# A change to a kernel

A Trainium2 kernel in raw Bass. Each change is traced through the code before it is run; then its result is given, and at the end why.

## The inputs

The reference program's inputs, by name, type and shape:

~~~text
L0_attn_u: float32 [4, 1024, 128]
L0_attn_nu_log: float32 [64]
L0_attn_theta_log: float32 [64]
L0_attn_gamma_log: float32 [64]
L0_attn_B_re: float32 [64, 128]
L0_attn_B_im: float32 [64, 128]
L0_attn_C_re: float32 [128, 64]
L0_attn_C_im: float32 [128, 64]
L0_attn_D: float32 [128, 128]
L0_ffn_ln1_w: float32 [128]
L0_ffn_ln2_w: float32 [128]
L0_ffn_wq: float32 [128, 128]
L0_ffn_wk: float32 [128, 128]
L0_ffn_wv: float32 [128, 128]
L0_ffn_wo: float32 [128, 128]
L0_ffn_gate_w: float32 [8, 128]
L0_ffn_w1: float32 [8, 256, 128]
L0_ffn_w2: float32 [8, 128, 256]
L0_ffn_w3: float32 [8, 256, 128]
~~~

## The kernel

This version passes the check below. Parts that the changes do not touch are left out, as marked.

~~~python
from contextlib import ExitStack
import numpy as np
import concourse.bass as bass
from concourse import mybir
F32 = mybir.dt.float32
BF16 = mybir.dt.bfloat16
I32 = mybir.dt.int32
U32 = mybir.dt.uint32
ALU = mybir.AluOpType
ACT = mybir.ActivationFunctionType
AX_X = mybir.AxisListType.X
P = 128
B, L, H = 4, 1024, 128
NS = 64
NH, HD = 16, 8
NE, INTER = 8, 256
TILES = L // P
HQ = 4
NQ = NH // HQ
QUADS = B * NQ
HALF = 512
PARTS = 3
PRODUCTS = 6
CROSS = PRODUCTS * HD
MAX_PARTS = 2
ROWS = MAX_PARTS + CROSS
Q_PLACES = (slice(0, 3), slice(3, 6, 2), slice(4, 5))
K_PLACES = (slice(2, 5), slice(0, 6, 5), slice(1, 2))
ODD = 64
VW = 32
BLOCKS = B * L // HALF
EARLY = BLOCKS - 2
CAP_A, CAP_B = EARLY * HALF, 2 * HALF
TILES_A, TILES_B = 56, 24
TILES_T = TILES_A + TILES_B
RW = H + 4
SPARE = 2 * B * L
YR = 8
ROWS_A, ROWS_B = (NE - 1) * CAP_A + TILES_A * P, (NE - 1) * CAP_B + TILES_B * P
BIG = 3.0e38
# ... lines 41 to 46 stand in the diff
    step(eng.tensor_scalar(y.bitcast(I32), t.bitcast(I32), -1.0, float(0x5F3759DF), ALU.mult, ALU.add))
def rsqrt_newton(eng, step, v, y, t):
    step(eng.scalar_tensor_tensor(t, y, -0.5, y, ALU.mult, ALU.mult))
    step(eng.tensor_tensor(t, t, v, ALU.mult))
# ... lines 51 to 55 left out
def build_program(nc, x, nu2, theta2, gamma_row, b_pack, b_swap, c_re_t, c_im_t, d_t, ln1, ln2,
# ... lines 57 to 59 left out
    with ctx:
        def sb(name, shape, dt=F32):
            return ctx.enter_context(nc.sbuf_tensor(name, shape, dt))
        def sem(name):
            return ctx.enter_context(nc.semaphore(name))
        q_parts = nc.dram_tensor("q_parts", [QUADS * CROSS, HQ * L], BF16).ap()
        k_parts = nc.dram_tensor("k_parts", [QUADS * CROSS, HQ * L], BF16).ap()
# ... lines 67 to 69 left out
        ws = sb("ws", [P, 4, L])
        wk4 = sb("wk4", [P, 4, L])
        vall = sb("vall", [P, QUADS, TILES, HQ * HD])
# ... lines 73 to 77 left out
        wC = sb("wC", [P, 2, H])
# ... lines 79 to 92 left out
        trig = sb("trig", [P, 16])
        tables = att[:, :, :, :].rearrange("p b t c -> p (b t c)")
        cos_t, sin_t = tables[:, 0:L], tables[:, L:2 * L]
        sgn_sin = tables[:, 2 * L:3 * L]
# ... lines 97 to 99 left out
        bu_back, state_back, x_cos, x_sin = (wk4[:, i, :] for i in range(4))
# ... lines 101 to 111 left out
        qpack = packs[:, 0:2 * L].bitcast(BF16).rearrange("p (s f a n) -> p s f a n", s=2, f=2, a=HQ // 2)
        kpack = packs[:, 2 * L:4 * L].bitcast(BF16).rearrange("p (s a l) -> p s a l", s=2, a=HQ // 2)
        vpad = sb("vpad", [P, 2, TILES, HQ, VW])
# ... lines 115 to 121 left out
        ones = sb("ones", [P, P])
        earlier = sb("earlier", [P, NE * NE])
# ... lines 124 to 140 left out
        a_T3, a_out, h_sq = (front[:, i * HALF:(i + 1) * HALF] for i in range(1, 4))
        h_rows = front[:, 4 * HALF:4 * HALF + 4 * RW].rearrange("p (k c) -> p k c", k=4)
        h_T = front[:, 4 * HALF + 4 * RW:5 * HALF + 4 * RW]
        sorted_rows = vall[:, :, :, :].rearrange("p n t c -> p (n t c)")
        x_nat = sorted_rows[:, 0:12 * RW].rearrange("p (g k c) -> p g k c", g=3, k=4)
        y_nat = wk4[:, :, :].rearrange("p a (b n) -> p (a b) n", n=HALF)
# ... lines 147 to 151 left out
        same = sorted_rows[:, LAST + 4 * RW + 72:LAST + 4 * RW + 84].rearrange("p (g k) -> p g k", g=3)
# ... lines 153 to 155 left out
        past = front[:, 5 * HALF + 4 * RW:5 * HALF + 4 * RW + TILES_A * NE].rearrange("p (n e) -> p n e", e=NE)
        skipped = h_sq[:, 0:TILES_A * NE].rearrange("p (n e) -> p n e", e=NE)
        place_f = front[:, 7 * HALF:7 * HALF + 4 * TILES_A].rearrange("p (k n) -> p k n", k=4)
        row_of = front[:, 7 * HALF + 4 * TILES_A:7 * HALF + 4 * TILES_A + TILES_T]
        table = front[:, 8 * HALF - 2 * TILES_T:8 * HALF].bitcast(I32).rearrange("p (k n) -> p k n", k=2)
# ... lines 161 to 163 left out
        gact = flat_ws[:, L:L + 2 * INTER].rearrange("p (b n) -> p b n", b=2)
        w_tile = flat_ws[:, L + 2 * INTER:L + 8 * INTER].rearrange("p (b n) -> p b n", b=3)
        hid = flat_ws[:, L + 8 * INTER:L + 12 * INTER].rearrange("p (b n) -> p b n", b=4)
# ... lines 167 to 169 left out
        x_in = [sem("x_in%d" % b) for b in range(B)]
        angle_in, wb_in, w_in, wl_in = sem("angle_in"), sem("wb_in"), sem("w_in"), sem("wl_in")
        rest_ready = sem("rest_ready")
        means, squares = sem("means"), sem("squares")
# ... lines 174 to 180 stand in the diff
        b_scaled = sem("b_scaled")
        u_turned, bu_done, y_done, a_turned, qk_done, v_done = (
            sem(n) for n in ("u_turned", "bu_done", "y_done", "a_turned", "qk_done", "v_done"))
        uT_saved, aT_saved = sem("uT_saved"), sem("aT_saved")
# ... lines 185 to 187 left out
        hi_ready = sem("hi_ready")
        rest_left = sem("rest_left")
        mid_ready, lo_ready = sem("mid_ready"), sem("lo_ready")
        v_saved = sem("v_saved")
# ... lines 192 to 197 stand in the diff
        row_full, row_free = sem("row_full"), sem("row_free")
        col_full, col_free = sem("col_full"), sem("col_free")
        pv_done = sem("pv_done")
        m_split, m_placed = sem("m_split"), sem("m_placed")
# ... lines 202 to 226 left out
        UNITS = 2 * TILES * HQ
        JOB = UNITS // 2
# ... lines 229 to 235 left out
        ROW_ITEMS = PAIRS + 2
# ... lines 237 to 278 left out
        def row_unit(p, opening):
            half, pair, qt, par = p // 16, p % 16 // 8, p % 8 // 2, p % 2
# ... lines 281 to 297 left out
        scale = float(np.float32(1.0) / np.sqrt(np.float32(HD)))
        @block.sync
        def _(sp):
# ... lines 301 to 303 left out
            for dst, src in ((wC[0:NS, 0, :], c_re_t), (wC[NS:P, 0, :], c_im_t),
# ... lines 305 to 307 left out
                sp.dma_start(dst, src).then_inc(w_in, 16)
# ... lines 309 to 311 left out
            for k in range(4):
                sp.dma_start(every[:, FILL * k:FILL * k + FILL, :],
                              prob[:, 0:2, :].rearrange("p a n -> p (a n)")[:, 0:4 * RW].unsqueeze(1)
                              .to_broadcast([P, FILL, 4 * RW])).then_inc(zero_out, 16)
            for dst, src in ((w13[:, 0], w1_t), (w13[:, 1], w3_t), (w2[:, :], w2_t)):
                sp.dma_start(dst, src).then_inc(wl_in, 16)
            def save_parts(b):
                for part, ready in enumerate((hi_ready, mid_ready, lo_ready)):
                    for w, (dram, places) in enumerate(((q_parts, Q_PLACES), (k_parts, K_PLACES))):
                        sp.wait_ge(ready, b * 2 + w + 1)
                        for j in range(NQ):
                            rows = dram[(b * NQ + j) * CROSS:(b * NQ + j + 1) * CROSS, :]
                            to = rows.rearrange("(o d) (h l) -> (d h) o l", o=PRODUCTS, h=HQ)[:, places[part], :]
                            sp.dma_start(to, parts[32 * j:32 * j + 32, w, part, :].unsqueeze(1)
                                         .to_broadcast([32, PARTS - part, L])).then_inc(parts_out, 16)
            def load_k(n, slot):
                for par in range(2):
                    r = par * ODD + MAX_PARTS
                    sp.dma_start(
                        kpack[r:r + CROSS, slot, :, :],
                        k_parts[bass.ds(n * CROSS, CROSS), :]
                        .rearrange("r (a b l) -> r a b l", b=2, l=L)[:, :, par, :]).then_inc(pack_in[slot], 16)
            def load_q(n, slot, half):
                for par in range(2):
# ... lines 336 to 340 left out
                    ).then_inc(pack_in[slot], 16)
            def place_maxima(slot, half):
                for par in range(2):
                    r = par * ODD
                    sp.dma_start(
                        qpack[r:r + MAX_PARTS, slot, half, :, :].rearrange("p a q -> p (a q)"),
                        mtr[16 * par:16 * par + 16, :]).then_inc(m_placed, 16)
# ... lines 348 to 359 left out
            def sp_quad(q):
                slot = q % 2
# ... lines 362 to 386 left out
            def load_y(t):
                if t >= 4:
                    sp.wait_ge(added, t - 3)
                sp.dma_start(y_two[:, t % 4 * 4:t % 4 * 4 + 4, :, :],
                             by_token[t * 2 * HALF:(t + 1) * 2 * HALF, :]
                             .rearrange("(k p s) h -> p k s h", k=4, s=2)).then_inc(y_in[t % 4], 16)
            def store(t):
                sp.wait_ge(added, t + 1)
                sp.dma_start(out[t * HALF:(t + 1) * HALF, :].rearrange("(t p) h -> p t h", p=P),
# ... lines 396 to 421 left out
            for t in range(EARLY, BLOCKS):
                store(t)
            sp.wait_ge(stored, 16 * BLOCKS)
# ... lines 425 to 430 stand in the diff
            gp.iota(iota8[:, :], pattern=[[1, NE]], base=0, channel_multiplier=0,
                    allow_small_or_imprecise_dtypes=True).then_inc(consts, 1)
            gp.iota(lane[:, :], pattern=[[1, 1]], base=0, channel_multiplier=1,
                    allow_small_or_imprecise_dtypes=True).then_inc(consts, 1)
            gp.iota(token[:, :], pattern=[[2 * P, 4]], base=0, channel_multiplier=2,
                    allow_small_or_imprecise_dtypes=True).then_inc(consts, 1)
            gp.memset(ident[:, :], 0.0).then_inc(consts, 1)
            gp.memset(ones[:, :], 1.0).then_inc(consts, 1)
            gp.memset(power[:, :], -0.5).then_inc(consts, 1)
            gp.iota(iota_t[:, :], pattern=[[1, TILES_A]], base=0, channel_multiplier=0,
                    allow_small_or_imprecise_dtypes=True).then_inc(consts, 1)
            gp.iota(ebase[:, 0, :], pattern=[[CAP_A, NE]], base=0, channel_multiplier=0,
                    allow_small_or_imprecise_dtypes=True).then_inc(consts, 1)
            gp.iota(ebase[:, 1, :], pattern=[[CAP_B, NE]], base=ROWS_A, channel_multiplier=0,
                    allow_small_or_imprecise_dtypes=True).then_inc(consts, 1)
            gp.wait_ge(consts, 9)
            gp.affine_select(out=ident[:, :], in_=ident[:, :], compare_op=ALU.not_equal, fill=1.0,
                             base=0, pattern=[[-1, P]], channel_multiplier=1).then_inc(consts, 1)
            gp.affine_select(out=tri[:, :], in_=ones[:, :], compare_op=ALU.is_gt, fill=0.0,
                             base=0, pattern=[[1, P]], channel_multiplier=-1).then_inc(consts, 1)
            gp.affine_select(out=earlier[:, :].rearrange("p (e f) -> p e f", e=NE),
                             in_=ones[:, 0:NE * NE].rearrange("p (e f) -> p e f", e=NE), compare_op=ALU.is_gt,
                             fill=0.0, base=0, pattern=[[-1, NE], [1, NE]], channel_multiplier=0).then_inc(consts, 1)
            gp.tensor_copy(run[:, 4, :], ebase[:, 0, :]).then_inc(consts, 1)
            def clear_maxima(slot):
                for par in range(2):
                    r = par * ODD
# ... lines 458 to 474 stand in the diff
                               ).then_inc(vpad_in, 1)
            def normalise(dst, src, mean, rstd, n, done, by):
                gp.tensor_tensor(dst, src, mean.to_broadcast([P, TILES, H]), ALU.subtract).then_inc(pool_centred, 1)
                gp.wait_ge(pool_centred, n + 1)
                gp.tensor_tensor(dst, dst, rstd.to_broadcast([P, TILES, H]), ALU.mult).then_inc(done, by)
            def tiles(buf, b):
                return buf[:, bass.ds(b * TILES, TILES), :]
            def keep_z(b, n):
                gp.wait_ge(a_ready, b * TILES + TILES)
                normalise(tiles(zres, b), tiles(xacc, b), mv[:, b % 2, :, 0:1],
                          roots[:, b % 2, 2 * TILES:3 * TILES].unsqueeze(2), n, z_kept, 1)
                gp.wait_ge(z_kept, B)
            def lower_parts(b):
                for w in range(2):
# ... lines 489 to 491 left out
                    gp.tensor_tensor(parts[:, w, 2, :], rest[:, w, :], parts[:, w, 1, :],
                                     ALU.subtract).then_inc(lo_ready, 1)
            steps = [0]
            def step(ins):
                ins.then_inc(gp_self, 1)
                steps[0] += 1
                gp.wait_ge(gp_self, steps[0])
            def later_roots():
                some = slice(2 * TILES, B * TILES)
# ... lines 501 to 503 left out
                step(gp.tensor_tensor(y, v, power[:, 0:1].to_broadcast([P, 2 * TILES]), ALU.pow))
# ... lines 505 to 511 left out
                ins.then_inc(rest_ready, 1)
            later_roots()
            for b in range(B - 1):
                lower_parts(b)
# ... lines 516 to 522 stand in the diff
                slot = q % 2
                gp.wait_ge(col_full, col_pos(UNITS - 1, q) + 1)
                gp.wait_ge(vpad_in, q + 2)
                gp.sem_inc(passed, 1)
                clear_maxima(slot)
                gp.wait_ge(q_clear, 2 * q + 6)
                gp.wait_ge(pv_done, (q + 1) * UNITS + RING)
                fill_values(q + 2, slot)
            four = lambda a: a.rearrange("p (t h) -> p t h", t=4)
            var, rstd, tmp = small[:, 5, 0:4], small[:, 6, 0:4], small[:, 7, 0:4]
            def fold(step, dst, src, part, op):
                step(gp.tensor_tensor(part[:, :, 0:4], src[:, :, 0:4], src[:, :, 4:8], op))
                step(gp.tensor_tensor(part[:, :, 0:2], part[:, :, 0:2], part[:, :, 2:4], op))
                step(gp.tensor_tensor(dst, part[:, :, 0], part[:, :, 1], op))
            def sum_h(t):
                h = zres[:, bass.ds(t * 4, 4), :]
                step(gp.tensor_tensor(h, h, four(a_out), ALU.add))
                gp.sem_inc(h_read, 1)
# ... lines 541 to 546 left out
                gp.sem_inc(passed, 1)
                step(gp.tensor_scalar(var, rstd, 1.0 / H, EPS, ALU.mult, ALU.add))
                step(gp.tensor_tensor(rstd, var, power[:, :], ALU.pow))
            def norm_h(t):
                for _ in range(2):
                    step(gp.tensor_tensor(tmp, rstd, rstd, ALU.mult))
                    step(gp.tensor_tensor(tmp, tmp, var, ALU.mult))
                    gp.sem_inc(passed, 1)
# ... lines 555 to 558 left out
                gp.tensor_tensor(rows_for(t)[:, :, 0:H], zres[:, bass.ds(t * 4, 4), :],
                                 rstd.unsqueeze(2).to_broadcast([P, 4, H]), ALU.mult).then_inc(f_norm, 1)
                gp.wait_ge(f_norm, t + 1)
            def pick_two(t):
# ... lines 563 to 571 left out
                gp.sem_inc(passed, 1)
                step(gp.tensor_scalar(by_row(equal), by_row(above), 0.0, None, ALU.is_equal))
                gp.sem_inc(passed, 1)
# ... lines 575 to 582 left out
                gp.sem_inc(passed, 1)
# ... lines 584 to 591 left out
            def place_tokens(t, ranks_saved):
                rows = rows_for(t)
                gp.wait_ge(f_tanh, t + 1)
                gp.sem_inc(passed, 1)
# ... lines 596 to 598 left out
                gp.sem_inc(passed, 1)
# ... lines 600 to 607 left out
                gp.sem_inc(passed, 1)
# ... lines 609 to 611 left out
                gp.sem_inc(passed, 1)
                step(gp.tensor_scalar(token[:, :], token[:, :], float(2 * HALF), None, ALU.add))
                gp.sem_inc(passed, 1)
# ... lines 615 to 618 left out
            def make_table():
# ... lines 620 to 641 left out
                gp.tensor_tensor(row_of[:, 0:n], row, lane[:, :].to_broadcast([P, n]), ALU.add).then_inc(f_tab, 1)
                gp.tensor_copy(table[:, 0, 0:n], expert).then_inc(f_tab, 1)
                gp.tensor_copy(table[:, 1, 0:n], row).then_inc(f_tab, 1)
# ... lines 645 to 696 left out
        def _(act):
            for dst, src in ((nu[:, :], nu2), (th[:, :], theta2)):
                act.dma_start(dst, src).then_inc(angle_in, 16)
            for dst, src in ((gam[:, :], gamma_row.to_broadcast([P, P])), (wB[:, 0, :], b_pack), (wB[:, 1, :], b_swap)):
                act.dma_start(dst, src).then_inc(wb_in, 16)
            act.wait_ge(angle_in, 16 * 2)
            act.activation(th[:, :], th[:, :], ACT.Exp).then_inc(lam_ready, 1)
            act.activation(nu[:, :], nu[:, :], ACT.Exp).then_inc(act_self, 1)
            act.wait_ge(act_self, 1)
            act.activation(lam[:, :], nu[:, :], ACT.Exp, scale=-1.0).then_inc(lam_ready, 1)
# ... lines 707 to 718 stand in the diff
            steps = [0]
            def normalise(dst, src, t0, negative_mean, rstd, done):
                for t in range(TILES):
                    ins = act.activation(dst(t), src[:, t0 + t, :], ACT.Identity, bias=negative_mean[:, t:t + 1])
# ... lines 723 to 725 left out
                for t in range(TILES):
                    ins = act.activation(dst(t), dst(t), ACT.Copy, scale=rstd[:, t:t + 1])
                ins.then_inc(*done)
            def norm_u(b):
                if b == 2:
                    act.wait_ge(rest_ready, 1)
                some = slice(b * TILES, b * TILES + TILES)
                normalise(lambda t: u_nat[:, t * H:(t + 1) * H], xacc, b * TILES, rx[:, 2, some], rx[:, 1, some],
                          (u_ready, TILES))
            def later_squares():
                unused = vall[:, :, :, :].rearrange("p n t c -> p (n t c)")
                spare = lambda n: unused[:, n * H:(n + 1) * H]
                for t in range(2 * TILES, B * TILES):
                    if t % TILES == 0:
                        act.wait_ge(x_in[t // TILES], 16)
                    ins = act.activation(spare(t - 2 * TILES), xacc[:, t, :], ACT.Identity, scale=-1.0 / H,
                                         accum_out=rx[:, 2, t:t + 1])
                ins.then_inc(means, 1)
                act.wait_ge(means, 1)
                for t in range(2 * TILES, B * TILES):
                    ins = act.activation(spare(t), xacc[:, t, :], ACT.Square, bias=rx[:, 2, t:t + 1],
                                         accum_out=rx[:, 0, t:t + 1])
                ins.then_inc(squares, 1)
                act.wait_ge(squares, 1)
            def norm_a(b):
                act.wait_ge(roots_ready, b + 1)
                for t in range(4, TILES):
                    act.activation(a_nat[:, t * H:(t + 1) * H], xacc[:, b * TILES + t, :], ACT.Identity,
                                   bias=off_za[:, b % 2, 1, t:t + 1],
                                   scale=roots[:, b % 2, 3 * TILES + t:3 * TILES + t + 1]).then_inc(a_ready, 1)
            def keep_z(b):
                act.wait_ge(z_offset, b + 1)
                for t in range(b * TILES, (b + 1) * TILES):
                    j = t % TILES
                    ins = act.activation(zres[:, t, :], xacc[:, t, :], ACT.Identity, bias=off_za[:, b % 2, 0, j:j + 1],
                                         scale=roots[:, b % 2, 2 * TILES + j:2 * TILES + j + 1])
                ins.then_inc(z_kept, 1)
            def save_v(b, first):
                act.wait_ge(v_done, b + 1)
                for half in range(2):
                    for j in range(NQ):
                        ins = act.activation(
                            vall[:, bass.ds(b * NQ + j, 1), half * 4:half * 4 + 4, :].rearrange("p a t c -> p (a t) c"),
                            ps[:, first + half, :].rearrange("p (t c) -> p t c", t=4)[:, :, 32 * j:32 * j + 32], ACT.Copy)
                ins.then_inc(v_saved, 1)
            def act_batch(b):
# ... lines 772 to 776 left out
                act.activation(a_T, bank(0, 2), ACT.Copy, scale=ln1c[:, 0:1]).then_inc(aT_saved, 1)
# ... lines 778 to 781 left out
                for w in range(2):
                    act.wait_ge(qk_done, b * 2 + (w + 1))
                    act.activation(parts[:, w, 0, :], bank(2 if last else 2 + 2 * w, 2), ACT.Copy,
# ... lines 785 to 797 stand in the diff
                act_batch(b)
            def col_copy(name, q, k):
                pos = item_pos(name, q, k)
                act.wait_ge(col_full, pos + 1)
                src = ps[:, col_bank(pos), :]
                if name in ("m_own", "m_next"):
                    ins = act.activation(mtr[:, :], src[0:HQ * 4 * MAX_PARTS, 0:P], ACT.Copy)
                elif name == "turn_a":
                    ins = act.activation(a_T3, src, ACT.Copy)
                elif name == "project":
                    act.wait_ge(h_read, k + 1)
                    ins = act.activation(a_out, src, ACT.Copy)
                elif name == "turn_h":
                    ins = act.activation(h_T, src, ACT.Copy, scale=ln2c[:, 0:1])
                elif name == "logits":
                    ins = act.activation(logit[:, :, :].rearrange("p t e -> p (t e)"), src[:, 0:4 * NE], ACT.Copy)
                else:
                    n = ("prefix", "totals").index(name)
                    ins = act.activation(ranks[:, n, :, :].rearrange("p t e -> p (t e)"), src[:, 0:4 * NE], ACT.Copy)
                ins.then_inc(col_free, 1)
            def save_o(units, half):
                act.wait_ge(pv_done, units + ((half + 1) * JOB + RING))
                act.activation(oT[:, :], bank(PV_BANK), ACT.Copy).then_inc(o_saved, 1)
            def shares(k):
                act.wait_ge(f_gap, k + 1)
                act.activation(tanh[:, :], gap[:, :], ACT.Tanh, scale=0.5).then_inc(f_tanh, 1)
# ... lines 824 to 835 left out
            def save_x(group):
# ... lines 837 to 839 left out
                act.activation(x_T[:, group % 2, :], bank(X_BANK), ACT.Copy, scale=ln2c[:, 0:1]).then_inc(x_saved, 1)
# ... lines 841 to 868 left out
            act.activation(mtr[:, :], ps[0:HQ * 4 * MAX_PARTS, col_bank(0), 0:P], ACT.Copy).then_inc(col_free, 1)
# ... lines 870 to 875 left out
            def save_y(j):
# ... lines 877 to 881 left out
                act.activation(y_nat[:, group % YR, j % 4 * H:(j % 4 + 1) * H],
                               ps[:, y_bank(j), 0:H], ACT.Copy,
                               scale=share[:, group, j % 4:j % 4 + 1]).then_inc(y_saved, 1)
            def late_copy(name, t):
                act.wait_ge(fr_full, LATE_POS[name, t] + 1)
                src = bank(FRONT_BANK)
                if name == "turn_a":
                    ins = act.activation(a_T3, src, ACT.Copy)
                elif name == "turn_h":
                    ins = act.activation(h_T, src, ACT.Copy, scale=ln2c[:, 0:1])
                elif name == "logits":
                    ins = act.activation(logit[:, :, :].rearrange("p t e -> p (t e)"), src[:, 0:4 * NE], ACT.Copy)
                else:
                    ins = act.activation(ranks[:, :, :, :].rearrange("p n t e -> p (n t e)"), src[:, 0:8 * NE], ACT.Copy)
# ... lines 896 to 909 left out
        def _(dve):
            count = [0]
            def chain(base):
                def step(ins):
                    ins.then_inc(dve_self, 1)
                    count[0] += 1
                    dve.wait_ge(dve_self, base + count[0])
# ... lines 917 to 919 left out
            def norm_u(b):
                col = lambda a, t: a[:, bass.ds(b * TILES + t, 1)]
                for t in range(TILES):
                    dve.tensor_scalar(u_nat[:, t * H:(t + 1) * H], tile(xacc, b, t), col(mvx[:, :, 0], t),
                                      col(rx[:, 1, :], t), ALU.subtract, ALU.mult).then_inc(u_ready, 1)
            step = chain(0)
            dve.sem_inc(rest_left, 2)
            dve.wait_ge(lam_ready, 1)
            step(dve.memset(trig[:, 15:16], float(np.pi / 2)))
            step(dve.tensor_scalar(trig[:, 0:1], th[:, :], float(1 / (2 * np.pi)), ROUND, ALU.mult, ALU.add))
            step(dve.tensor_scalar(trig[:, 1:2], trig[:, 0:1], ROUND, None, ALU.subtract))
# ... lines 931 to 937 stand in the diff
                some = slice(first * TILES, last * TILES)
                for t in range(first * TILES, last * TILES):
                    ins = dve.bn_stats(st6[:, t, :], xacc[:, t, :])
# ... lines 941 to 946 left out
                step(dve.tensor_scalar(rx[:, 2, some], mvx[:, some, 0], -1.0, None, ALU.mult))
            mean_and_root(0, 2)
            norm_u(0)
# ... lines 950 to 985 stand in the diff
                step(dve.tensor_tensor(state_back, bank(4, 2), sgn_sin[:, :], ALU.mult))
                dve.sem_inc(bu_read, 1)
                for half in range(2):
                    c = slice(half * HALF, (half + 1) * HALF)
                    step(dve.tensor_tensor(bu_back[:, c], bu_back[:, c], state_back[:, c], ALU.add))
                    step(dve.tensor_tensor_scan(state_back[:, c], lam[:, 0:1].to_broadcast([P, HALF]), bu_back[:, c],
                                                state_back[:, HALF - 1:HALF] if half else 0.0, ALU.mult, ALU.add))
                    dve.tensor_tensor(x_cos[:, c], state_back[:, c], cos_t[:, c], ALU.mult).then_inc(z_ready, 1)
                    dve.tensor_tensor(x_sin[:, c], state_back[:, c], sin_t[:, c], ALU.mult).then_inc(z_ready, 1)
            def norm_a(step, b):
                for half in range(2):
                    dve.wait_ge(y_done, 2 * b + half + 1)
                    xb = xacc[:, b * TILES + half * 4:b * TILES + half * 4 + 4, :].rearrange("p t h -> p (t h)")
                    step(dve.tensor_tensor(xb, bank(6 + half), xb, ALU.add))
                    if half:
                        dve.sem_inc(y_taken, 1)
                    for t in range(half * 4, half * 4 + 4):
                        ins = dve.bn_stats(st6[:, t, :], tile(xacc, b, t))
                step(ins)
                dve.sem_inc(passed, 1)
# ... lines 1006 to 1017 left out
                for t in range(4):
                    dve.tensor_scalar(a_nat[:, t * H:(t + 1) * H], tile(xacc, b, t), stats[:, t, 0:1],
                                      y[:, TILES + t:TILES + t + 1], ALU.subtract, ALU.mult).then_inc(a_ready, 1)
# ... lines 1021 to 1023 left out
            def split_part(b, w):
# ... lines 1025 to 1028 left out
                dve.scalar_tensor_tensor(rest[:, w, :], bank(first, 2), (scale, 1.0)[w],
                                         parts[:, w, 0, :], ALU.mult, ALU.subtract).then_inc(rest_left, 1)
            def maxima(p0, p1, base, opening=False):
                for p in range(p0, p1):
                    pos = pair_pos(p, opening)
                    half, pair, qt, par, first = row_unit(p, opening)
                    dve.wait_ge(row_full, base + (pos + 1))
# ... lines 1036 to 1046 left out
            def split_maxima(half, last_pair, before):
                dve.wait_ge(row_free, last_pair)
                dve.tensor_copy(mpart[:, :, 0, :, :], nmax[:, half, :, :, :]).then_inc(dve_self, 1)
                dve.wait_ge(dve_self, before + 1)
                dve.tensor_tensor(mpart[:, :, 1, :, :], nmax[:, half, :, :, :], mpart[:, :, 0, :, :],
                                  ALU.subtract).then_inc(m_split, 1)
            def finish_o(quad, half, full, o_bank, before):
                dve.wait_ge(row_full, full)
                o = bank(o_bank).rearrange("p (g c) -> p g c", c=VW)
                dve.reciprocal(rden[:, :], o[:, :, HD]).then_inc(dve_self, 1)
                dve.wait_ge(dve_self, before + 1)
                by_head = lambda a: a.rearrange("p (t h) d -> p t h d", t=4)
                dve.tensor_tensor(
                    att[:, quad // NQ, half * 4:half * 4 + 4, quad % NQ * HQ * HD:(quad % NQ + 1) * HQ * HD]
                    .rearrange("p t (h d) -> p t h d", h=HQ), by_head(o[:, :, 0:HD]),
                    by_head(rden[:, :].unsqueeze(2).to_broadcast([P, 4 * HQ, HD])), ALU.mult).then_inc(row_free, 1)
# ... lines 1063 to 1071 left out
            def dve_quad(i, slot, own, last=False):
                base = i * (2 * ROW_ITEMS) + slot * ROW_ITEMS
# ... lines 1074 to 1147 left out
            def late_front(t):
# ... lines 1149 to 1155 left out
                else:
                    dve.wait_ge(fr_full, LATE_POS["project", t] + 1)
                    step(dve.tensor_tensor(h, bank(FRONT_BANK).rearrange("p (k c) -> p k c", k=4), h, ALU.add))
                    dve.sem_inc(fr_free, 1)
# ... lines 1160 to 1190 left out
                dve.tensor_tensor(gap[:, :], top[:, :, 0], top[:, :, 1], ALU.subtract).then_inc(f_gap, 1)
# ... lines 1192 to 1241 left out
                dve.tensor_copy(table[:, 0, TILES_A:TILES_T], expert).then_inc(late_tab, 1)
                dve.tensor_copy(table[:, 1, TILES_A:TILES_T], row).then_inc(late_tab, 1)
# ... lines 1244 to 1279 left out
                count[0] += 1
        @block.tensor
        def _(pe):
            pe.sem_inc(pv_done, RING)
# ... lines 1284 to 1290 stand in the diff
            def turn_u(b):
                pe.wait_ge(u_ready, b * TILES + TILES)
                for t in range(TILES):
                    ins = pe.transpose(bank(0, 2)[:, t * P:(t + 1) * P], u_nat[:, t * H:(t + 1) * H], ident[:, :])
                ins.then_inc(u_turned, 1)
            def product_bu(b):
                pe.wait_ge(uT_saved, b + 1)
                pe.wait_ge(rest_left, b * 2)
                for i in range(2):
                    for half in range(2):
                        ins = pe.matmul(bank(2 + 2 * i + half), wB[:, i, :], u_T[b % 2][:, half * 512:(half + 1) * 512],
                                        start=True, stop=True)
                ins.then_inc(bu_done, 1)
            def product_y(b):
                for t in range(TILES):
                    if t % 4 == 0:
                        pe.wait_ge(z_ready, b * 4 + t // 2 + 2)
                    c = slice(t * P, (t + 1) * P)
                    o = bank(6, 2)[:, c]
                    for k, (lhs, rhs) in enumerate(((x_cos, wC[:, 0, :]), (x_sin, wC[:, 1, :]), (u_T[b % 2], wD[:, :]))):
# ... lines 1311 to 1314 left out
            def score_row(p, kh, slot, base, opening=False):
                half, pair, qt, par, first = row_unit(p, opening)
                r = par * ODD
                if kh == 0 and (not opening or p >= 2):
                    pe.wait_ge(row_free, base + (pair_pos(p, opening) - 1))
                ins = pe.matmul(bank(first + kh), qpack[r:r + ROWS, slot, half, pair, qt * P:(qt + 1) * P],
                                kpack[r:r + ROWS, slot, pair, kh * HALF:(kh + 1) * HALF], start=True, stop=True)
# ... lines 1322 to 1331 left out
            def project_half(w, o, half):
                return pe.matmul(bank(o + half), w[:, :], a_T[:, half * 512:(half + 1) * 512], start=True, stop=True)
            def project_v(t0, t1, first=0):
                for t in range(t0, t1):
                    c = slice(t * P, (t + 1) * P)
# ... lines 1337 to 1358 left out
                    project_v(0, TILES).then_inc(v_done, 1)
                    pe.wait_ge(v_saved, b + 1)
            def last_half(b):
# ... lines 1362 to 1369 stand in the diff
                turn_a(b)
                score_unit(2)
                score_unit(3)
# ... lines 1373 to 1392 left out
                score_unit(10)
                project_v(4, TILES).then_inc(v_done, 1)
                score_unit(11)
# ... lines 1396 to 1404 stand in the diff
            last_half(B - 1)
            def free_col(pos):
                if pos >= 3:
                    pe.wait_ge(col_free, pos - 2)
            def score_col(v, q):
                half, kt, head = v // JOB, v % JOB // HQ, head_of(v, q)
                pos = col_pos(v, q)
                r = head % 2 * ODD
                slot = q % 2
                free_col(pos)
                pe.matmul(bank(col_bank(pos)), kpack[r:r + ROWS, slot, head // 2, kt * P:(kt + 1) * P],
                          qpack[r:r + ROWS, slot, half, head // 2, :],
                          start=True, stop=True).then_inc(col_full, 1)
            def weigh_values(g, q):
                pe.wait_ge(col_free, col_pos(4 * g + 3, q) + 1)
                for v in range(4 * g, 4 * g + 4):
                    head = head_of(v, q)
                    kt = g % TILES
                    pe.matmul(ps[32 * head:32 * head + VW, PV_BANK, :], vpad[:, q % 2, kt, head, :],
                              prob[:, v % RING, :],
                              start=(kt == 0), stop=(kt == TILES - 1), skip_group_check=True).then_inc(pv_done, 1)
            def turn_maxima(job, pos):
                pe.wait_ge(m_split, job + 1)
                free_col(pos)
                pe.matmul(ps[0:HQ * 4 * MAX_PARTS, col_bank(pos), 0:P],
# ... lines 1430 to 1530 left out
            def group(g, q, opening=False):
                i, slot = q // 2, q % 2
# ... lines 1533 to 1537 left out
                if has_next and g == 4:
                    pe.wait_ge(pack_in[1 - slot], PACK * (i + slot + 1))
                    pe.wait_ge(q_clear, 2 * q + 4)
# ... lines 1541 to 1645 left out
~~~

## The check

Each version is built for the chip and then run in the instruction-level simulator with its race detector on. The run must end, and the outputs must be finite and agree with the reference within bounds. A version can fail by a data race, a semaphore race, a deadlock, NaN or inf, wrong values, a read of memory that it has not written, or a refusal by the build. The simulator fills memory that was never written with NaN and refuses most reads of bytes that still belong to an earlier tile.

## Change 1, to the kernel above

~~~diff
--- before.py
+++ after.py
@@ -41,6 +41,7 @@
 IC = INTER // P
 EPS = 1e-5
 ROUND = 1.5 * 2.0 ** 23
+SHORT = 1.5 * 2.0 ** 13
 TWO_PI = (6.28125, 0.0019350051879882812, 3.0199159819567e-07)
 def rsqrt_seed(eng, step, v, y, t):
     step(eng.tensor_scalar(t.bitcast(I32), v.bitcast(I32), 1, None, ALU.logical_shift_right))
@@ -174,7 +175,9 @@
         consts = sem("consts")
         dve_self = sem("dve_self")
         act_self = sem("act_self")
-        lam_ready, sin_ready = sem("lam_ready"), sem("sin_ready")
+        lam_ready, sin_ready, cos_ready = sem("lam_ready"), sem("sin_ready"), sem("cos_ready")
+        steps_in, turns_taken, angle_ready, arc = sem("steps_in"), sem("turns_taken"), sem("angle_ready"), sem("arc")
+        sines = sem("sines")
         trig_red = sem("trig_red")
         y_taken = sem("y_taken")
         bu_read, centred, pool_centred = sem("bu_read"), sem("centred"), sem("pool_centred")
@@ -192,6 +195,7 @@
         parts_out = sem("parts_out")
         pack_in = [sem("pack_in0"), sem("pack_in1")]
         pads = sem("pads")
+        padded = sem("padded")
         passed = sem("passed")
         q_clear = sem("q_clear")
         vpad_in = sem("vpad_in")
@@ -425,6 +429,9 @@
         @block.gpsimd
         def _(gp):
             blank = prob[:, 0:2, :].rearrange("p a n -> p (a n)")[:, 0:4 * RW].rearrange("p (r c) -> p r c", r=4)
+            gp.iota(x_cos, pattern=[[1, L]], base=0, channel_multiplier=0,
+                    allow_small_or_imprecise_dtypes=True).then_inc(steps_in, 1)
+            gp.memset(kpack[0:MAX_PARTS, :, :, :], 1.0).then_inc(pads, 1)
             gp.memset(blank[:, :, 0:H], 0.0).then_inc(zeros, 1)
             gp.memset(blank[:, :, H:H + 1], float(SPARE)).then_inc(zeros, 1)
             gp.memset(blank[:, :, H + 1:RW], -1.0).then_inc(zeros, 1)
@@ -458,17 +465,8 @@
                     gp.memset(qpack[r:r + MAX_PARTS, slot, :, :, :], 0.0).then_inc(q_clear, 1)
             gp.wait_ge(consts, 13)
             gp.tensor_copy(ident16[:, :], ident[:, :]).then_inc(pads, 1)
-            gp.wait_ge(pads, 1)
-            for par in range(2):
-                r = par * ODD
-                gp.memset(kpack[r:r + MAX_PARTS, :, :, :], 1.0).then_inc(pads, 1)
-            clear_maxima(0)
-            clear_maxima(1)
-            gp.wait_ge(pads, 3)
-            gp.wait_ge(q_clear, 4)
-            gp.memset(vpad[:, :, :, :, :], 0.0).then_inc(pads, 1)
-            gp.wait_ge(pads, 4)
-            gp.memset(vpad[:, :, :, :, HD:HD + 1], 1.0).then_inc(pads, 1)
+            gp.wait_ge(turns_taken, 1)
+            gp.memset(kpack[ODD:ODD + MAX_PARTS, :, :, :], 1.0).then_inc(pads, 1)
             def fill_values(n, slot):
                 gp.tensor_copy(vpad[:, slot, :, :, 0:HD],
                                vall[:, bass.ds(n, 1), :, :].rearrange("p a t (h d) -> p (a t) h d", h=HQ)
@@ -516,7 +514,7 @@
             keep_z(B - 1, 0)
             lower_parts(B - 1)
             gp.wait_ge(v_saved, B)
-            gp.wait_ge(pads, 5)
+            gp.wait_ge(pads, 3)
             fill_values(0, 0)
             fill_values(1, 1)
             def refill(q):
@@ -707,12 +705,7 @@
             act.wait_ge(wb_in, 16 * 3)
             act.activation(gam[:, :], gam[:, :], ACT.Exp).then_inc(lam_ready, 1)
             act.wait_ge(trig_red, 1)
-            act.activation(trig[:, 3:4], trig[:, 2:3], ACT.Sin, scale=0.5).then_inc(sin_ready, 1)
-            act.activation(trig[:, 5:6], trig[:, 4:5], ACT.Sin, scale=-0.5,
-                           bias=trig[:, 15:16]).then_inc(sin_ready, 1)
-            act.wait_ge(w_in, 16 * 12)
-            act.mul(wC[NS:P, 0, :], wC[NS:P, 0, :], -1.0).then_inc(b_scaled, 1)
-            act.mul(wC[:, 1, :], wC[:, 1, :], -1.0).then_inc(b_scaled, 1)
+            act.activation(trig[:, 7:8], trig[:, 2:3], ACT.Sin, scale=0.5)
             def save_u(b):
                 act.wait_ge(u_turned, b + 1)
                 act.activation(u_T[b % 2], bank(0, 2), ACT.Copy).then_inc(uT_saved, 1)
@@ -785,13 +778,47 @@
                                    scale=(scale, 1.0)[w]).then_inc(hi_ready, 1)
                 if not last:
                     keep_z(b)
+                if b == 1:
+                    clear_values()
+                if 1 <= b < B - 1:
+                    clear_maxima(b - 1)
                 if b + 3 < B:
                     norm_u(b + 3)
                 if b >= B - 2:
                     save_v(b, 0)
+            def table(half):
+                c = slice(half * HALF, (half + 1) * HALF)
+                arcs, sine, cosine = sgn_sin[:, c], x_sin[:, c], bu_back[:, c]
+                act.wait_ge(angle_ready, half + 1)
+                act.activation(arcs, state_back[:, c], ACT.Abs).then_inc(arc, 1)
+                act.activation(sine, state_back[:, c], ACT.Sin, scale=0.5).then_inc(sin_ready, 1)
+                act.wait_ge(arc, half + 1)
+                act.activation(cosine, arcs, ACT.Sin, scale=-0.5, bias=trig[:, 15:16]).then_inc(sin_ready, 1)
+                act.wait_ge(sin_ready, 2 * half + 1)
+                act.activation(cos_t[:, c], sine, ACT.Square).then_inc(sines, 1)
+                act.wait_ge(sines, half + 1)
+                act.activation(cos_t[:, c], cos_t[:, c], ACT.Identity, scale=-2.0, bias=1.0).then_inc(cos_ready, 1)
+            def clear_values():
+                act.wait_ge(consts, 5)
+                act.activation(vpad[:, :, :, :, :].rearrange("p s t h c -> p (s t h c)"),
+                               ones[:, 0:1].to_broadcast([P, 2 * TILES * HQ * VW]), ACT.Copy, scale=0.0).then_inc(padded, 1)
+                act.wait_ge(padded, 1)
+                act.activation(vpad[:, :, :, :, HD:HD + 1].rearrange("p s t h c -> p (s t h) c"),
+                               ones[:, 0:2 * TILES * HQ].unsqueeze(2), ACT.Copy).then_inc(padded, 1)
+            def clear_maxima(slot):
+                for par in range(2):
+                    r = par * ODD
+                    act.activation(qpack[r:r + MAX_PARTS, slot, :, :, :].rearrange("p f a n -> p (f a n)"),
+                                   ones[r:r + MAX_PARTS, 0:1].to_broadcast([MAX_PARTS, 2 * (HQ // 2) * HALF]),
+                                   ACT.Copy, scale=0.0).then_inc(q_clear, 1)
+            later_squares()
             save_u(0)
+            table(0)
+            table(1)
+            act.wait_ge(w_in, 16 * 12)
+            act.mul(wC[NS:P, 0, :], wC[NS:P, 0, :], -1.0).then_inc(b_scaled, 1)
+            act.mul(wC[:, 1, :], wC[:, 1, :], -1.0).then_inc(b_scaled, 1)
             norm_u(1)
-            later_squares()
             save_u(1)
             norm_u(2)
             for b in range(B):
@@ -931,7 +958,19 @@
             step(dve.scalar_tensor_tensor(trig[:, 2:3], trig[:, 1:2], -TWO_PI[0], th[:, :], ALU.mult, ALU.add))
             step(dve.scalar_tensor_tensor(trig[:, 2:3], trig[:, 1:2], -TWO_PI[1], trig[:, 2:3], ALU.mult, ALU.add))
             step(dve.scalar_tensor_tensor(trig[:, 2:3], trig[:, 1:2], -TWO_PI[2], trig[:, 2:3], ALU.mult, ALU.add))
-            dve.scalar_tensor_tensor(trig[:, 4:5], trig[:, 2:3], -1.0, trig[:, 2:3], ALU.mult, ALU.max).then_inc(trig_red, 1)
+            dve.sem_inc(trig_red, 1)
+            whole, part, turns, sign = (trig[:, i:i + 1] for i in (3, 4, 5, 6))
+            dve.memset(sign[0:NS], 2.0)
+            dve.memset(sign[NS:P], -2.0)
+            dve.tensor_scalar(turns, trig[:, 2:3], float(1 / (2 * np.pi)), None, ALU.mult)
+            step(dve.tensor_scalar(whole, trig[:, 2:3], SHORT, None, ALU.add))
+            step(dve.tensor_scalar(whole, whole, SHORT, None, ALU.subtract))
+            step(dve.scalar_tensor_tensor(part, whole, -1.0, trig[:, 2:3], ALU.mult, ALU.add))
+            time, turn, angle = x_cos, bu_back, state_back
+            dve.wait_ge(steps_in, 1)
+            step(dve.tensor_scalar(turn, time, turns, ROUND, ALU.mult, ALU.add))
+            step(dve.tensor_scalar(turn, turn, ROUND, None, ALU.subtract))
+            dve.sem_inc(turns_taken, 1)
             def mean_and_root(first, last):
                 for b in range(first, last):
                     dve.wait_ge(x_in[b], 16)
@@ -950,36 +989,20 @@
             dve.wait_ge(lam_ready, 3)
             for i in range(2):
                 dve.tensor_tensor(wB[:, i, :], wB[:, i, :], gam[:, :], ALU.mult).then_inc(b_scaled, 1)
-            dve.wait_ge(sin_ready, 2)
-            cw, sw, cx, sx, t0 = (trig[:, i:i + 1] for i in (6, 7, 8, 9, 10))
-            sh, ch = trig[:, 3:4], trig[:, 5:6]
-            step(dve.scalar_tensor_tensor(sw, sh, 2.0, ch, ALU.mult, ALU.mult))
-            step(dve.scalar_tensor_tensor(t0, sh, -2.0, sh, ALU.mult, ALU.mult))
-            step(dve.tensor_scalar(cw, t0, 1.0, None, ALU.add))
-            dve.memset(cos_t[:, 0:1], 1.0)
-            step(dve.memset(sin_t[:, 0:1], 0.0))
-            cy, sy = trig[:, 11:12], trig[:, 12:13]
-            width, level = 1, 0
-            while width < L:
-                if level % 3 == 0:
-                    step(dve.tensor_tensor(t0, cw, cw, ALU.mult))
-                    step(dve.scalar_tensor_tensor(t0, sw, sw, t0, ALU.mult, ALU.add))
-                    step(dve.tensor_scalar(t0, t0, -0.5, 1.5, ALU.mult, ALU.add))
-                    dve.tensor_tensor(cw, cw, t0, ALU.mult)
-                    step(dve.tensor_tensor(sw, sw, t0, ALU.mult))
-                lo, hi = slice(0, width), slice(width, 2 * width)
-                dve.tensor_tensor(cx, sw, sw, ALU.mult)
-                dve.scalar_tensor_tensor(sy, cw, 2.0, sw, ALU.mult, ALU.mult)
-                dve.tensor_scalar(bu_back[:, lo], sin_t[:, lo], sw, None, ALU.mult)
-                step(dve.tensor_scalar(state_back[:, lo], cos_t[:, lo], sw, None, ALU.mult))
-                dve.scalar_tensor_tensor(cy, cw, cw, cx, ALU.mult, ALU.subtract)
-                dve.scalar_tensor_tensor(cos_t[:, hi], cos_t[:, lo], cw, bu_back[:, lo], ALU.mult, ALU.subtract)
-                step(dve.scalar_tensor_tensor(sin_t[:, hi], sin_t[:, lo], cw, state_back[:, lo], ALU.mult, ALU.add))
-                (cw, sw), (cy, sy) = (cy, sy), (cw, sw)
-                width *= 2
-                level += 1
-            dve.tensor_copy(sgn_sin[0:NS, :], sin_t[0:NS, :])
-            step(dve.tensor_scalar(sgn_sin[NS:P, :], sin_t[NS:P, :], -1.0, None, ALU.mult))
+            for half in range(2):
+                c = slice(half * HALF, (half + 1) * HALF)
+                step(dve.tensor_scalar(angle[:, c], time[:, c], whole, None, ALU.mult))
+                step(dve.scalar_tensor_tensor(angle[:, c], turn[:, c], -TWO_PI[0], angle[:, c], ALU.mult, ALU.add))
+                step(dve.scalar_tensor_tensor(angle[:, c], time[:, c], part, angle[:, c], ALU.mult, ALU.add))
+                step(dve.scalar_tensor_tensor(angle[:, c], turn[:, c], -TWO_PI[1] - TWO_PI[2], angle[:, c],
+                                              ALU.mult, ALU.add))
+                dve.sem_inc(angle_ready, 1)
+            for half in range(2):
+                c = slice(half * HALF, (half + 1) * HALF)
+                dve.wait_ge(sin_ready, 2 * half + 2)
+                dve.scalar_tensor_tensor(sin_t[:, c], x_sin[:, c], 2.0, bu_back[:, c], ALU.mult, ALU.mult)
+                step(dve.scalar_tensor_tensor(sgn_sin[:, c], x_sin[:, c], sign, bu_back[:, c], ALU.mult, ALU.mult))
+            dve.wait_ge(cos_ready, 2)
             def states(step, b):
                 dve.wait_ge(bu_done, b + 1)
                 dve.tensor_tensor(bu_back, bank(2, 2), cos_t[:, :], ALU.mult)
@@ -1284,7 +1307,7 @@
             pe.sem_inc(h_read, 1)
             pe.wait_ge(consts, 13)
             pe.wait_ge(w_in, 16 * 12)
-            pe.wait_ge(b_scaled, 4)
+            pe.wait_ge(b_scaled, 2)
             def unused_products(n, to=0):
                 for _ in range(n):
                     pe.matmul(ps[:, to, 0:2 * P], ident16[:, :], ident[:, :].bitcast(BF16), start=True, stop=True)
@@ -1362,8 +1385,8 @@
                 pe.wait_ge(y_taken, b + 1)
                 pe.wait_ge(bu_read, b + 1)
                 pe.wait_ge(pack_in[0], PACK)
-                pe.wait_ge(q_clear, 2)
-                pe.wait_ge(pads, 5)
+                pe.wait_ge(q_clear, 4)
+                pe.wait_ge(pads, 3)
                 score_unit(0)
                 score_unit(1)
                 unused_products(24)
@@ -1396,9 +1419,10 @@
             turn_u(0)
             product_bu(0)
             turn_u(1)
-            pe.wait_ge(pads, 1)
+            pe.wait_ge(pads, 2)
             pe.wait_ge(bu_read, 1)
             unused_products(22, to=6)
+            pe.wait_ge(b_scaled, 4)
             product_y(0)
             for b in range(B - 1):
                 batch(b)
~~~

### Trace

1. The diff, hunk by hunk.
- Constant `SHORT`.
- New semaphores `cos_ready`, `steps_in`, `turns_taken`, `angle_ready`, `arc`, `sines`, `padded`.
- GpSimd head: an iota into `x_cos` (`steps_in`), then the `kpack[0:2]` memset (`pads`).
- GpSimd middle: the `qpack` clears and `vpad` memsets go; `kpack[64:66]` is set after `turns_taken`.
- GpSimd wait before `fill_values`: `pads` 5 becomes 3.
- ScalarE: one unsignalled Sin into `trig[:, 7:8]`; the `wC` negations move later.
- ScalarE: new `table`, `clear_values`, `clear_maxima`; `later_squares` moves first.
- VectorE: `trig_red` by `sem_inc`; `whole`, `part`, `turns`, `sign`; `turn` in `bu_back`.
- VectorE: the doubling loop gives way to `angle` in `state_back`, then `sin_t`, `sgn_sin`.
- TensorE: `b_scaled` 4 becomes 2; `q_clear` 2 becomes 4; `pads` 5 becomes 3 and 1 becomes 2; `b_scaled` 4 added before `product_y(0)`.

2. `pads`. It now has three increments, all on GpSimd: the `kpack[0:MAX_PARTS]` memset, the `ident16` copy, the `kpack[ODD:...]` memset. Waits for 3 need all three. Can `pe.wait_ge(pads, 2)` be met without the `ident16` copy? The removed `gp.wait_ge(pads, 1)` used to separate that copy from the memsets. The third increment now stands behind `gp.wait_ge(turns_taken, 1)`, which does not cover the copy. The Trainium skill, GPSIMD Engine Reference, says each Q7 core takes every instruction in turn and an instruction completes only when all eight cores are done, so the completions come in order. Value 2 is the copy.

3. `b_scaled`. Four increments remain: two from VectorE (`wB` times `gam`), two from ScalarE (`wC` negated). The new `pe.wait_ge(b_scaled, 2)` must mean the VectorE pair, since `product_bu(0)` reads `wB`. Could a ScalarE increment count toward 2? The `act.mul` lines follow `save_u(0)`, which waits on `u_turned` 1; `turn_u(0)` comes after TensorE's wait. They also follow `table(1)`, which waits `angle_ready` 2, raised after the `wB` products. Only VectorE can supply 1 and 2. `product_y(0)` reads `wC` behind the new wait for 4.

4. A cycle at the start? VectorE waits `steps_in` 1, GpSimd's first instruction. GpSimd waits `turns_taken`, raised early by VectorE with no need of later GpSimd work. `later_squares` needs only `x_in[2]`, `x_in[3]`. `save_u(0)` needs VectorE `norm_u(0)`, then the `wB` products (`lam_ready` 3, early on ScalarE), then `turn_u(0)`. `table` needs `angle_ready`, which does not depend on `table`. VectorE then waits `sin_ready` 2 and 4 and `cos_ready` 2, all raised by `table`. The chain unrolls without a loop.

5. VectorE scalars. `turns` is written without `step`, and the next instruction is a stepped one into `whole`; the reader `tensor_scalar(turn, time, turns, ...)` comes three steps later. `sign` is written by two memsets at partitions 0 and 64 before those steps. `trig[:, 2:3]` is finished by a step before `sem_inc(trig_red, 1)`. ScalarE writes column 7, which no printed line reads now. Columns 3 to 6 are VectorE's alone.

6. The angle tables, half 0 then half 1. VectorE writes `state_back[:, c]` in four steps and raises `angle_ready`. ScalarE writes `sgn_sin[:, c]` (abs), `x_sin[:, c]`, then `bu_back[:, c]` after `arc`. `bu_back[:, c]` held `turn`, whose last VectorE reader for that half ended before `angle_ready` `half + 1`; half 1 of `turn` is untouched by `table(0)`. `act.wait_ge(sin_ready, 2 * half + 1)` is 1 for half 0 and 3 for half 1, the sine each time. VectorE overwrites `sgn_sin[:, c]` after `sin_ready` 2 or 4, past the cosine that read it. Later, `states` overwrites `x_sin` only after `cos_ready` 2, which follows `sines`, so the Square read is done. These orderings hold.

7. Values. `SHORT` has spacing 2^-10, so `whole` is a multiple of 2^-10 of at most 12 bits, and `time * whole` is exact for time up to 1023. `turn` is at most about 512, and `turn * 6.28125` is exact. The angle lands in about [-π, π], so the Sin arguments are within [-π/2, π/2] and [0, π/2]. `cos_t` is 1 − 2·sin², `sin_t` is 2·sin·cos, `sign` gives +sin on rows 0 to 63 and −sin above, matching the removed lines. The immediate `bias=1.0` is an allowed form on ScalarE.

8. `q_clear`. ScalarE clears slot 0 in `act_batch(1)` (values 1, 2) and slot 1 in `act_batch(2)` (3, 4). TensorE waits for 4 in `last_half(3)`; `act_batch(2)` needs only `batch(2)` work, so no cycle. GpSimd's `refill(0)` adds 5, 6 and waits `2 * 0 + 6`, after `col_full`, which follows TensorE's wait for 4. Counts agree with the passing code. Whether `load_q` waits on anything related lies in omitted lines; it writes rows 2 to 49 and 66 to 113, apart from the cleared rows by the pattern of `load_k`.

9. `vpad`. The removed block zeroed it and set column `HD` on GpSimd, ending at `pads` 5, and `gp.wait_ge(pads, 5)` guarded `fill_values`. Now `clear_values` on ScalarE zeroes all of `vpad`, waits `padded` 1, writes the ones column and raises `padded` to 2. No printed line waits for `padded` 2. Is the zeroing ordered before `fill_values`? ScalarE itself waited `padded` 1, so it is complete before any later ScalarE signal, and GpSimd waits `v_saved` 4 from `save_v(3)`. Closed. Is the ones write ordered? It touches column 8; `fill_values` writes columns 0 to 7, so no overlap. TensorE reads it in `weigh_values`, after `q_clear` 4 and `col_free`, both raised by ScalarE instructions issued after it. The Trainium skill, PSUM — Partial Sum Buffer, says the ScalarE queue is strict FIFO and an increment on an engine instruction fires at completion. The signal of a later activation is the only order here; it is the thinnest link.

10. New ScalarE operands. `clear_values` needs `ones`: `act.wait_ge(consts, 5)` counts the fifth GpSimd increment, the `ones` memset; the nine are issued without waits but complete in order as in step 2. `ones[:, 0:64]` matches 2·8·4 = 64 elements. `clear_maxima` starts at partitions 0 and 64 for both input and output, with 2·2·512 = 2048 elements, equal to the slot's `(f a n)` extent. Scale 0 on 1.0 gives 0.

11. Aliasing from moved work. `later_squares` writes `vall` scratch earlier, and `table` writes `wk4` and the `tables` view of `att`; these are distinct tensors. `kpack[0:2]` is set at the very start; where `packs` is allocated is not printed, and the wait on `turns_taken` before the second memset has no visible target.

12. Weighing. No certain fault is found. The possible ones, in order: the detector's view of the unwaited `padded` 2 write, `pads` 2 with a third increment not gated on the copy, and accuracy of the new Sin tables. The riskiest new access is TensorE's read of the `vpad` ones column, closed by `pe.wait_ge(q_clear, 4)` on later ScalarE instructions. The forecast is a pass.

Verdict before the run: it passes the check (chance of passing: 66 in 100).

### Result

The version failed with a data race.

~~~text
RaceCondition: Serialization hazard (Pool instruction with Q7 core 4 writing SBUF partitions 64-79 then Pool instruction with Q7 core 0 writing SBUF partitions 64-79): the earlier instruction is Pool instruction #24 and engine Pool is only synchronized with Pool instructions through #23 when the current instruction issues; two Q7 cores both reading, or both writing, the same 16 SBUF partitions at the same time can corrupt data and hang the Pool engine (seen on trn2 hardware). Make the Pool engine wait for the earlier instruction's completion before it issues the current one.
Earlier instruction:
I-1107 :  PL TensorCopy wait:S[consts]>=13 out=[dt.bfloat16@ident16_set:[[128, 128], [1, 128]]] in=[dt.float32@ident_set:[[128, 128], [1, 128]]]  update:S[pads]++1
Current instruction:
I-1109 :  PL Memset wait:S[turns_taken]>=1 out=[dt.bfloat16@packs_set+528384:[[8192, 2], [1, 4096]]] mode=Const constant=16256  update:S[pads]++1
~~~

## Trying a fix

The message names two Pool instructions. I-1107 (#24) is `gp.tensor_copy(ident16[:, :], ident[:, :])`, start partition 0, so core 4 writes partitions 64-79. I-1109 is the memset of `kpack[ODD:ODD + MAX_PARTS]`, start partition 64, so core 0 writes there. Pool is known finished only through #23. The change deleted `gp.wait_ge(pads, 1)`; the new wait for `turns_taken`, raised by VectorE, says nothing of the copy. `pads` now counts the early `kpack[0:MAX_PARTS]` memset as well, so the copy needs a wait for 2 before the memset. Removing `gp.wait_ge(pads, 3)` left the mirror slip: core 0 may still write 64-79 when core 4 starts the full-height work of `later_roots`, likely in its left-out first lines. A wait for 3 belongs directly after the memset.

~~~diff
--- before.py
+++ after.py
@@ -466,6 +466,8 @@
             gp.wait_ge(consts, 13)
             gp.tensor_copy(ident16[:, :], ident[:, :]).then_inc(pads, 1)
+            gp.wait_ge(pads, 2)
             gp.wait_ge(turns_taken, 1)
             gp.memset(kpack[ODD:ODD + MAX_PARTS, :, :, :], 1.0).then_inc(pads, 1)
+            gp.wait_ge(pads, 3)
             def fill_values(n, slot):
                 gp.tensor_copy(vpad[:, slot, :, :, 0:HD],
~~~

Both sides of the core 0 memset are now fenced by Pool's own completions. The third `pads` increment also follows the two that `pe.wait_ge(pads, 2)` counts, so that wait is sound. The counts 2 and 3 are raised by earlier Pool instructions, and `turns_taken` needs only `steps_in` and early VectorE work, so no cycle arises. What remains is a fault hidden by this early stop: the moved ScalarE work, the new tables' accuracy, or left-out lines. A pass is likely. Chance of passing: 77 in 100.

The patched version passed the check.

The run confirms that the race is gone and nothing behind it fails; it was not run on a chip. The patch cures the fault, giving up the overlap of the copy, the memset and the next Pool instruction. No run tested `gp.wait_ge(pads, 3)` alone, and its need rests on left-out lines of `later_roots`. "`turns_taken` needs only `steps_in` and early VectorE work" is false: VectorE first waits for `lam_ready` 1, from ScalarE.

## Why change 1 failed

The rule that decides the case comes from the message: two Pool instructions in which different Q7 cores both read, or both write, the same 16 SBUF partitions need a completion wait or an explicit drain between them, even on different tensors. Before the change, the removed `gp.wait_ge(pads, 1)` stood between the copy and the memsets and supplied it.

The message reports corruption and hangs seen on trn2.

The trace in hindsight. Step 2 stood on the fault: "The removed `gp.wait_ge(pads, 1)` used to separate that copy from the memsets." It asked only whether TensorE's wait for 2 could be met without the copy, and so treated the removed wait as a matter of the count. It never asked why GpSimd waited on itself between writes to two different tensors. The removed block showed the pattern: self-waits stood before and after the group of memsets that includes the one starting at partition 64.

That completions come in order, which step 2 infers and step 10 reuses for `consts` 5, does not help here. The Trainium skill, GPSIMD Engine Reference, warns that one core may start the next instruction while another is still writing for the earlier one.

Of step 12's possible faults, the ungated third `pads` increment is gone in the patched version through the same wait. The unwaited `padded` 2 stands there unchanged, and the check passed with it, as step 9 argued. The Sin tables passed too.

To carry over. When a change removes a GpSimd wait on its own earlier instruction, list the GpSimd instructions that no completion wait separates any more. Count the Q7 cores from each operand's start partition, and look for two different cores that both read, or both write, the same 16 partitions; the same core on both sides is not this hazard. A write starting at partition 64 after a 128-partition write starting at 0 needed a completion wait here, though the tensors differed.
